# A change to a kernel

A Trainium2 kernel in Tile for eight cores. Each change is traced through the code before it is run; then its result is given, and at the end why.

## The inputs

From the reference program:

~~~python
kernel_name = 'mk_conv_preact_d2_conv_nchw128_fa776f'
_drawn_inputs = setup_float32
def setup_float32(seed: int = 0):
    np.random.seed(seed)
    _w = jnp.asarray
    def _rec_inputs():
        import jax
        import jax.numpy as jnp
        _gk = jax.random.key(0)
        x = -0.0003929 + 0.9999 * jax.random.normal(jax.random.fold_in(_gk, 1), (8, 128, 128, 128), jnp.float32)
        return x
    x = _rec_inputs()
    def _L0_conv_setup():
        import jax, jax.numpy as jnp
        import numpy as np
        HEADS = 4
        DIM_HEAD = 32
        DIM = 128
        HIDDEN = HEADS * DIM_HEAD
        key = jax.random.key(0)
        k1, k2, k3, k4 = jax.random.split(key, 4)
        B, C, H, W = (8, DIM, 128, 128)
        x = jax.random.normal(k1, (B, C, H, W), dtype=jnp.float32)
        w_qkv = jax.random.normal(k2, (3 * HIDDEN, DIM), dtype=jnp.float32) * (1.0 / np.sqrt(DIM))
        w_out = jax.random.normal(k3, (DIM, HIDDEN), dtype=jnp.float32) * (1.0 / np.sqrt(HIDDEN))
        b_out = jax.random.normal(k4, (DIM,), dtype=jnp.float32) * 0.01
        return {'x': x, 'w_qkv': w_qkv, 'w_out': w_out, 'b_out': b_out}
    _L0_conv_all = _L0_conv_setup()
    _L0_conv_in = {k: v for k, v in _L0_conv_all.items() if k in ('w_qkv', 'w_out', 'b_out', )}
    del _L0_conv_all
    def _L1_conv_setup():
        import jax, jax.numpy as jnp
        import numpy as np
        K = 3
        OUT = 128
        PAD = K // 2
        key = jax.random.key(0)
        k1, k2 = jax.random.split(key)
        x = jax.random.normal(k1, (32, 128, 56, 56), dtype=jnp.float32)
        weight = jax.random.normal(k2, (K * K * OUT, 128), dtype=jnp.float32) * 0.05
        return {'x': x, 'weight': weight}
    _L1_conv_all = _L1_conv_setup()
    _L1_conv_in = {k: v for k, v in _L1_conv_all.items() if k in ('weight', )}
    del _L1_conv_all
    return {
        "x": x,
        "L0_conv_w_qkv": _L0_conv_in["w_qkv"],
        "L0_conv_w_out": _L0_conv_in["w_out"],
        "L0_conv_b_out": _L0_conv_in["b_out"],
        "L1_conv_weight": _L1_conv_in["weight"],
    }
def setup_float32(seed=0):
    import zlib
    import numpy as np
    out = dict(_drawn_inputs(seed))
    spreads = {}
    factors = {'L0_conv_b_out': 6.295}
    for name, (base, spread) in spreads.items():
        noise = np.random.default_rng([zlib.crc32(name.encode()), seed]).standard_normal(out[name].shape)
        drawn = base * np.exp(spread * noise) if base else spread * noise
        out[name] = jnp.asarray(drawn.astype(out[name].dtype))
    for name, factor in factors.items():
        out[name] = (out[name] * factor).astype(out[name].dtype)
    return out
def setup_inputs():
    return {k: jnp.asarray(v).astype(jnp.bfloat16) for k, v in setup_float32(0).items()}
~~~

## The kernel

This version passes the check below. Lines that stand in the diff are not repeated here, as marked.

~~~python
# ... lines 1 to 22 stand in the diff
        a = ArmIdentity(k, n=128)
        if a.logical == want:
            return a
    raise AssertionError("no such core")
def kernel(tc, ins, outs):
    nc = tc.nc
    out = outs[0]
    x_in = ins["x"]
    wqkv, wout = ins["L0_conv_w_qkv"], ins["L0_conv_w_out"]
    bout, wconv = ins["L0_conv_b_out"], ins["L1_conv_weight"]
    eye = np.eye(128, dtype=np.float32)
# ... lines 34 to 284 stand in the diff
~~~

## The check

Each version is built for the chip and then run in the instruction-level simulator with its race detector on. The run must end, and the outputs must be finite and agree with the reference within bounds. A version can fail by a data race, a semaphore race, a deadlock, NaN or inf, wrong values, a read of memory that it has not written, or a refusal by the build. The simulator fills memory that was never written with NaN and refuses most reads of bytes that still belong to an earlier tile. Tile gives a tile its slot at its first write; tiles of one tag take their slots in the order in which the code first writes them, while other ready work may be reordered; a deadlock over slots is found when the kernel is built.

## Change 1, to the kernel above

~~~diff
--- before.py
+++ after.py
@@ -1,22 +1,27 @@
 import numpy as np
 import concourse.bass as bass
 import concourse.tile as tile
+from contextlib import ExitStack
 from concourse import mybir
-from concourse.libnrt import PhysicalAddress
+from concourse.libnrt import ArmIdentity
 from concourse.kernels.custom_comms.operand import get_peer_info
 F32 = mybir.dt.float32
 BF = mybir.dt.bfloat16
 ALU = mybir.AluOpType
 ACTF = mybir.ActivationFunctionType
 ENG = mybir.EngineType
+G = 4
+NR = G
+R = 128 // G
+PX = R * 128
+CR = 8
+NC = R // CR
+CPX = CR * 128
+NSLOT = 5
 HW = 16384
-NBLK = 128
-CH = 2048
-NCH = HW // CH
 def input_shard_spec():
-    return {"x": (("core_a", "core_b", "hbm"), None, None, None)}
+    return {}
 def _core_of_rank(arm, r):
-    from concourse.libnrt import ArmIdentity
     want = arm.logical - arm.logical % 8 + r
     base = int(arm) - int(arm) % 8
     for k in range(base, base + 8):
@@ -34,251 +39,386 @@
     ga = np.kron(np.eye(32, dtype=np.float32), np.full((4, 4), 0.25, np.float32))
     msk = np.kron(np.eye(4, dtype=np.float32), np.ones((32, 32), np.float32))
     consts = nc.inline_tensor(np.concatenate([eye, ga, msk], 1), name="consts_k")
-    pid_stage = nc.dram_tensor("stage_out", [8, 128, HW], BF)
-    from contextlib import ExitStack
+    edge = np.ones((8, 128, 4), np.float32)
+    for r in range(8):
+        edge[r, :, 0] = 0.0 if r % G == 0 else 1.0
+        edge[r, :, 1] = 0.0 if r % G == G - 1 else 1.0
+    edge[:, :, 2:4] = 1.0 - edge[:, :, 0:2]
+    edges = nc.inline_tensor(edge, name="edges_k")
+    pid = nc.partition_id()
+    h = pid % G
+    grp = pid // G
     es = ExitStack()
     with es:
         cst = es.enter_context(tc.sbuf_pool(name="cst", bufs=1))
         big = es.enter_context(tc.sbuf_pool(name="big", bufs=1))
-        sm = es.enter_context(tc.sbuf_pool(name="sm", bufs=1))
-        x = big.tile([128, HW], BF, name="x")
-        for j in range(NCH):
-            nc.sync.dma_start(out=x[:, j * CH:(j + 1) * CH],
-                              in_=x_in[0, :, j * 16:(j + 1) * 16, :].rearrange("c h w -> c (h w)"))
+        sm = es.enter_context(tc.sbuf_pool(name="sm", bufs=2))
+        ps = es.enter_context(tc.psum_pool(name="ps", bufs=1))
+        xs = []
+        for k in range(NR):
+            xk = big.tile([128, R + 2, 128], BF, name=f"x{k}")
+            xs.append(xk)
+        def load_x(k, parts):
+            n = R // parts
+            for j in range(parts):
+                nc.sync.dma_start(out=xs[k][:, 1 + j * n:1 + (j + 1) * n, :],
+                                  in_=x_in[bass.ds(grp * NR + k, 1), :, bass.ds(h * R + j * n, n), :].rearrange("b c h w -> c (b h) w"))
+        load_x(0, 4)
         ct = cst.tile([128, 384], F32, name="ct")
         nc.scalar.dma_start(out=ct[:], in_=consts[:, :])
         wq_l = cst.tile([128, 3, 128], BF, name="wq_l")
         nc.scalar.dma_start(out=wq_l[:], in_=wqkv[:, :].rearrange("(t d) c -> d t c", t=3))
+        ed = cst.tile([128, 4], F32, name="ed")
+        nc.scalar.dma_start(out=ed[:], in_=edges[bass.ds(pid, 1), :, :].rearrange("a p f -> p (a f)"))
+        load_x(1, 1)
         wo_l = cst.tile([128, 128], BF, name="wo_l")
         nc.scalar.dma_start(out=wo_l[:], in_=wout[:, :])
         bo = cst.tile([128, 1], BF, name="bo")
         nc.scalar.dma_start(out=bo[:], in_=bout[:].rearrange("(c o) -> c o", o=1))
         wc_l = cst.tile([128, 9, 128], BF, name="wc_l")
         nc.scalar.dma_start(out=wc_l[:], in_=wconv[:, :].rearrange("(t o) i -> o t i", t=9))
+        for k in range(2, NR):
+            load_x(k, 1)
+        for k in range(NR):
+            for (row, dst, mk) in (((h * R + 127) % 128, 0, 0), ((h * R + R) % 128, R + 1, 1)):
+                nc.sync.dma_start(out=xs[k][:, dst, :],
+                                  in_=x_in[bass.ds(grp * NR + k, 1), :, bass.ds(row, 1), :].rearrange("b c h w -> c (b h w)"))
         eyef, gaf, mskf = ct[:, 0:128], ct[:, 128:256], ct[:, 256:384]
         eyeb = cst.tile([128, 128], BF, name="eyeb")
         nc.vector.tensor_copy(out=eyeb[:], in_=eyef)
         onesf = cst.tile([128, 128], F32, name="onesf")
         nc.vector.memset(onesf[:], 1.0)
-        bof = cst.tile([128, 1], F32, name="bof")
-        nc.vector.tensor_copy(out=bof[:], in_=bo[:])
+        xTs = []
+        for i in range(2):
+            xt = big.tile([128, R, 130], BF, name=f"xT{i}")
+            nc.vector.memset(xt[:, :, 128:130], 1.0)
+            xTs.append(xt)
+        xTs = [xTs[k % 2] for k in range(NR)]
         wkT = cst.tile([128, 128], BF, name="wkT")
         wvT = cst.tile([128, 128], BF, name="wvT")
         woT = cst.tile([128, 128], BF, name="woT")
         wcT = cst.tile([128, 9, 128], BF, name="wcT")
-        xT = big.tile([128, NBLK, 130], BF, name="xT")
-        nc.gpsimd.memset(xT[:, :, 128:130], 1.0)
-        with tc.psum_pool(name="ps1", bufs=1) as ps1:
-            wt_ps = ps1.tile([128, 6, 128], BF, name="wt_ps", tag="tp", bufs=3)
+        ws = cst.tile([128, 9, 128], BF, name="ws")
+        bof = cst.tile([128, 1], F32, name="bof")
+        ex1 = [big.tile([128, G, 130], F32, name=f"exa{k}") for k in range(NR)]
+        ex2 = [big.tile([128, G, 130], F32, name=f"exb{k}") for k in range(NR)]
+        land = [big.tile([128, 7, CPX], BF, name=f"land{s}") for s in range(NSLOT)]
+        NSTEP = NR * NC
+        def weights_early():
+            wt_ps = ps.tile([128, 8, 128], BF, name="wt_ps", tag="wk", bufs=3)
             nc.tensor.transpose(wt_ps[:, 0], wq_l[:, 1], eyeb[:])
+            nc.vector.tensor_copy(out=wkT[:], in_=wt_ps[:, 0])
+        def weights_mid():
+            wt_ps = ps.tile([128, 8, 128], BF, name="wt_ps2", tag="wk", bufs=3)
             nc.tensor.transpose(wt_ps[:, 1], wq_l[:, 2], eyeb[:])
             nc.tensor.transpose(wt_ps[:, 2], wo_l[:], eyeb[:])
-            nc.vector.tensor_copy(out=wkT[:], in_=wt_ps[:, 0])
             nc.vector.tensor_copy(out=wvT[:], in_=wt_ps[:, 1])
             nc.vector.tensor_copy(out=woT[:], in_=wt_ps[:, 2])
-            gram = ps1.tile([128, 512], F32, name="gram")
-            for g in range(NBLK // 8):
-                tp = ps1.tile([128, 8, 128], BF, name="tp", tag="tp", bufs=3)
+            nc.vector.tensor_copy(out=bof[:], in_=bo[:])
+        def weights_late():
+            for q in range(3):
+                ctp = ps.tile([128, 8, 128], BF, name="ctp", tag="wk", bufs=3)
+                for t in range(3):
+                    nc.tensor.transpose(ctp[:, t], wc_l[:, q * 3 + t], eyeb[:])
+                nc.vector.tensor_copy(out=wcT[:, q * 3:(q + 1) * 3], in_=ctp[:, 0:3])
+            wr = cst.tile([128, 3, 3, 128], F32, name="wr")
+            wv4 = wcT[:].rearrange("p (a b) o -> p a b o", a=3)
+            for (ry, a0, a1) in ((0, 1, 2), (1, 0, 1), (2, 0, 1)):
+                nc.gpsimd.tensor_add(out=wr[:, ry], in0=wv4[:, a0], in1=wv4[:, a1])
+                if ry == 1:
+                    nc.gpsimd.tensor_add(out=wr[:, ry], in0=wr[:, ry], in1=wv4[:, 2])
+            ws4 = ws[:].rearrange("p (a b) o -> p a b o", a=3)
+            wtmp = cst.tile([128, 3, 128], F32, name="wtmp")
+            nc.gpsimd.tensor_add(out=ws4[:, :, 0], in0=wr[:, :, 1], in1=wr[:, :, 2])
+            nc.gpsimd.tensor_add(out=wtmp[:], in0=wr[:, :, 0], in1=wr[:, :, 1])
+            nc.gpsimd.tensor_copy(out=ws4[:, :, 2], in_=wtmp[:])
+            nc.gpsimd.tensor_add(out=ws4[:, :, 1], in0=wtmp[:], in1=wr[:, :, 2])
+        st = [dict() for _ in range(NR)]
+        def stage1(k):
+            gram = ps.tile([128, 512], F32, name="gram", tag="acc", bufs=2)
+            x, xT = xs[k], xTs[k]
+            for g in range(R // 8):
+                tp = ps.tile([128, 8, 128], BF, name="tp", tag="wk", bufs=3)
                 for b in range(8):
-                    blk = g * 8 + b
-                    nc.tensor.transpose(tp[:, b], x[:, blk * 128:(blk + 1) * 128], eyeb[:])
-                if g % 3 == 2:
+                    nc.tensor.transpose(tp[:, b], x[:, 1 + g * 8 + b, :], eyeb[:])
+                if g % 2 == 1:
                     nc.scalar.copy(out=xT[:, g * 8:(g + 1) * 8, 0:128], in_=tp[:])
                 else:
                     nc.vector.tensor_copy(out=xT[:, g * 8:(g + 1) * 8, 0:128], in_=tp[:])
                 for b in range(8):
                     blk = g * 8 + b
                     nc.tensor.matmul(gram[:, 0:129], lhsT=xT[:, blk, 0:128], rhs=xT[:, blk, 0:129],
-                                     start=(blk == 0), stop=(blk == NBLK - 1))
+                                     start=(blk == 0), stop=(blk == R - 1))
+            nc.vector.tensor_copy(out=ex1[k][:, 0, 0:129], in_=gram[:, 0:129])
+        def stats(k):
+            s = st[k]
+            gt = sm.tile([128, 129], F32, name="gt")
+            nc.vector.tensor_reduce(out=gt[:], in_=ex1[k][:, :, 0:129].rearrange("p g f -> p f g"),
+                                    axis=mybir.AxisListType.X, op=ALU.add)
             mE = sm.tile([128, 2], F32, name="mE")
-            nc.vector.tensor_scalar(out=mE[:, 0:1], in0=gram[:, 128:129], scalar1=1.0 / HW, scalar2=None, op0=ALU.mult)
+            nc.vector.tensor_scalar(out=mE[:, 0:1], in0=gt[:, 128:129], scalar1=1.0 / HW, scalar2=None, op0=ALU.mult)
             junk = sm.tile([128, 128], F32, name="junk")
-            nc.vector.tensor_tensor_reduce(out=junk[:], in0=gram[:, 0:128], in1=eyef, scale=1.0 / HW, scalar=0.0,
+            nc.vector.tensor_tensor_reduce(out=junk[:], in0=gt[:, 0:128], in1=eyef, scale=1.0 / HW, scalar=0.0,
                                            op0=ALU.mult, op1=ALU.add, accum_out=mE[:, 1:2])
-            g1p = ps1.tile([128, 512], F32, name="g1p", tag="misc", bufs=2)
+            g1p = ps.tile([128, 512], F32, name="g1p", tag="ms", bufs=1)
             nc.tensor.matmul(g1p[:, 0:2], lhsT=gaf, rhs=mE[:], start=True, stop=True)
             g1 = sm.tile([128, 2], F32, name="g1")
             nc.vector.tensor_copy(out=g1[:], in_=g1p[:, 0:2])
-            r1 = sm.tile([128, 1], F32, name="r1")
             gsq = sm.tile([128, 1], F32, name="gsq")
             nc.vector.tensor_mul(out=gsq[:], in0=g1[:, 0:1], in1=g1[:, 0:1])
-            nc.vector.scalar_tensor_tensor(out=r1[:], in0=g1[:, 1:2], scalar=1e-5, in1=gsq[:], op0=ALU.add, op1=ALU.subtract)
-            nc.scalar.activation(out=r1[:], in_=r1[:], func=ACTF.Sqrt)
-            nc.vector.reciprocal(out=r1[:], in_=r1[:])
+            ve = sm.tile([128, 1], F32, name="ve")
+            nc.vector.scalar_tensor_tensor(out=ve[:], in0=g1[:, 1:2], scalar=1e-5, in1=gsq[:], op0=ALU.add, op1=ALU.subtract)
+            ln = sm.tile([128, 1], F32, name="ln")
+            nc.scalar.activation(out=ln[:], in_=ve[:], func=ACTF.Ln)
+            r1 = sm.tile([128, 1], F32, name="r1")
+            nc.scalar.activation(out=r1[:], in_=ln[:], func=ACTF.Exp, scale=-0.5)
             wkTs = sm.tile([128, 128], BF, name="wkTs")
             nc.vector.tensor_scalar(out=wkTs[:], in0=wkT[:], scalar1=r1[:], scalar2=None, op0=ALU.mult)
+            s.update(gt=gt, mE=mE, g1=g1, r1=r1, wkTs=wkTs)
+        def stats_late(k):
+            s = st[k]
+            mE, g1, r1, gt = s["mE"], s["g1"], s["r1"], s["gt"]
             dg = sm.tile([128, 3, 128], F32, name="dg")
             nc.vector.tensor_scalar(out=dg[:, 0], in0=eyef, scalar1=mE[:, 0:1], scalar2=None, op0=ALU.mult)
             nc.vector.tensor_scalar(out=dg[:, 1], in0=eyef, scalar1=g1[:, 0:1], scalar2=None, op0=ALU.mult)
             nc.vector.tensor_scalar(out=dg[:, 2], in0=eyef, scalar1=r1[:], scalar2=None, op0=ALU.mult)
-            bcp = ps1.tile([128, 512], F32, name="bcp", tag="misc", bufs=2)
+            bcp = ps.tile([128, 512], F32, name="bcp", tag="ms", bufs=1)
             nc.tensor.matmul(bcp[:, 0:384], lhsT=onesf[:], rhs=dg[:].rearrange("p a b -> p (a b)"), start=True, stop=True)
             g1bc = sm.tile([128, 128], F32, name="g1bc")
-            nc.vector.tensor_copy(out=g1bc[:], in_=bcp[:, 128:256])
+            nc.scalar.copy(out=g1bc[:], in_=bcp[:, 128:256])
             wqs = sm.tile([128, 128], BF, name="wqs")
             nc.vector.tensor_tensor(out=wqs[:], in0=wq_l[:, 0], in1=bcp[:, 256:384], op=ALU.mult)
             covx = sm.tile([128, 130], F32, name="covx")
-            nc.vector.tensor_scalar(out=junk[:], in0=bcp[:, 0:128], scalar1=mE[:, 0:1], scalar2=None, op0=ALU.mult)
-            nc.vector.scalar_tensor_tensor(out=covx[:, 0:128], in0=gram[:, 0:128], scalar=1.0 / HW, in1=junk[:],
+            junk2 = sm.tile([128, 128], F32, name="junk2")
+            nc.vector.tensor_scalar(out=junk2[:], in0=bcp[:, 0:128], scalar1=mE[:, 0:1], scalar2=None, op0=ALU.mult)
+            nc.vector.scalar_tensor_tensor(out=covx[:, 0:128], in0=gt[:, 0:128], scalar=1.0 / HW, in1=junk2[:],
                                            op0=ALU.mult, op1=ALU.subtract)
             nc.vector.tensor_sub(out=covx[:, 128:129], in0=mE[:, 0:1], in1=g1[:, 0:1])
             nc.vector.tensor_copy(out=covx[:, 129:130], in_=g1[:, 0:1])
             gb = sm.tile([128, 1], F32, name="gb")
             nc.vector.tensor_add(out=gb[:], in0=g1[:, 0:1], in1=bof[:])
-        with tc.psum_pool(name="ps2", bufs=1) as ps2:
-            for q in range(3):
-                ctp = ps2.tile([128, 3, 128], BF, name="ctp", tag="ctp", bufs=1)
-                for t in range(3):
-                    nc.tensor.transpose(ctp[:, t], wc_l[:, q * 3 + t], eyeb[:])
-                nc.vector.tensor_copy(out=wcT[:, q * 3:(q + 1) * 3], in_=ctp[:])
-            pacc = ps2.tile([128, 512], F32, name="pacc")
-            eT = big.tile([128, NBLK, 128], BF, name="eT")
-            for g in range(NBLK // 4):
-                kp = ps2.tile([128, 4, 128], F32, name="kp", tag="kp", bufs=4)
+            s.update(g1bc=g1bc, wqs=wqs, covx=covx, gb=gb)
+        def stage2(k):
+            x, xT = xs[k], xTs[k]
+            wkTs = st[k]["wkTs"]
+            pacc = ps.tile([128, 512], F32, name="pacc", tag="acc", bufs=2)
+            eT = big.tile([128, R, 128], BF, name="eT", bufs=2)
+            for g in range(R // 4):
+                kp = ps.tile([128, 4, 128], F32, name="kp", tag="wk", bufs=3)
                 for b in range(4):
-                    blk = g * 4 + b
-                    nc.tensor.matmul(kp[:, b], lhsT=x[:, blk * 128:(blk + 1) * 128], rhs=wkTs[:], start=True, stop=True)
+                    nc.tensor.matmul(kp[:, b], lhsT=x[:, 1 + g * 4 + b, :], rhs=wkTs[:], start=True, stop=True)
                 nc.scalar.activation(out=eT[:, g * 4:(g + 1) * 4], in_=kp[:], func=ACTF.Exp)
                 for b in range(4):
                     blk = g * 4 + b
                     nc.tensor.matmul(pacc[:, 0:129], lhsT=eT[:, blk], rhs=xT[:, blk, 0:129],
-                                     start=(blk == 0), stop=(blk == NBLK - 1))
+                                     start=(blk == 0), stop=(blk == R - 1))
+            nc.vector.tensor_copy(out=ex2[k][:, 0, 0:129], in_=pacc[:, 0:129])
+        def chain(k):
+            s = st[k]
+            g1bc, wqs, covx, gb, r1 = s["g1bc"], s["wqs"], s["covx"], s["gb"], s["r1"]
+            def mt(n, dt=F32):
+                return ps.tile([128, n], dt, name="mp", tag="ms", bufs=1)
             P = sm.tile([128, 129], F32, name="P")
-            nc.vector.tensor_copy(out=P[:], in_=pacc[:, 0:129])
-        ws = cst.tile([128, 9, 128], BF, name="ws")
-        wr = cst.tile([128, 3, 3, 128], F32, name="wr")
-        wv4 = wcT[:].rearrange("p (a b) o -> p a b o", a=3)
-        for (ry, a0, a1) in ((0, 1, 2), (1, 0, 1), (2, 0, 1)):
-            nc.vector.tensor_add(out=wr[:, ry], in0=wv4[:, a0], in1=wv4[:, a1])
-            if ry == 1:
-                nc.vector.tensor_add(out=wr[:, ry], in0=wr[:, ry], in1=wv4[:, 2])
-        ws4 = ws[:].rearrange("p (a b) o -> p a b o", a=3)
-        wtmp = cst.tile([128, 3, 128], F32, name="wtmp")
-        nc.vector.tensor_add(out=ws4[:, :, 0], in0=wr[:, :, 1], in1=wr[:, :, 2])
-        nc.vector.tensor_add(out=wtmp[:], in0=wr[:, :, 0], in1=wr[:, :, 1])
-        nc.vector.tensor_copy(out=ws4[:, :, 2], in_=wtmp[:])
-        nc.vector.tensor_add(out=ws4[:, :, 1], in0=wtmp[:], in1=wr[:, :, 2])
-        wp = sm.tile([128, 9, 128], BF, name="wp")
-        bias9 = sm.tile([128, 9], F32, name="bias9")
-        with tc.psum_pool(name="ps3", bufs=1) as ps3:
+            nc.vector.tensor_reduce(out=P[:], in_=ex2[k][:, :, 0:129].rearrange("p g f -> p f g"),
+                                    axis=mybir.AxisListType.X, op=ALU.add)
             rS = sm.tile([128, 1], F32, name="rS")
             nc.vector.reciprocal(out=rS[:], in_=P[:, 128:129])
             pn = sm.tile([128, 128], BF, name="pn")
             nc.vector.scalar_tensor_tensor(out=pn[:], in0=P[:, 0:128], scalar=rS[:], in1=g1bc[:], op0=ALU.mult, op1=ALU.subtract)
-            pnTp = ps3.tile([128, 128], BF, name="pnTp", tag="m", bufs=2)
+            pnTp = mt(128, BF)
             nc.tensor.transpose(pnTp[:], pn[:], eyeb[:])
             pnT = sm.tile([128, 128], BF, name="pnT")
             nc.vector.tensor_scalar(out=pnT[:], in0=pnTp[:], scalar1=r1[:], scalar2=None, op0=ALU.mult)
-            cxp = ps3.tile([128, 128], F32, name="cxp", tag="m", bufs=2)
+            cxp = mt(128)
             nc.tensor.matmul(cxp[:], lhsT=pnT[:], rhs=wvT[:], start=True, stop=True)
             cx = sm.tile([128, 128], BF, name="cx")
             nc.vector.tensor_tensor(out=cx[:], in0=cxp[:], in1=mskf, op=ALU.mult)
-            up = ps3.tile([128, 128], F32, name="up", tag="m", bufs=2)
+            up = mt(128)
             nc.tensor.matmul(up[:], lhsT=cx[:], rhs=wqs[:], start=True, stop=True)
             u = sm.tile([128, 128], BF, name="u")
             nc.vector.tensor_copy(out=u[:], in_=up[:])
-            mp = ps3.tile([128, 2, 128], F32, name="mp", tag="m", bufs=2)
-            nc.tensor.matmul(mp[:, 0], lhsT=u[:], rhs=woT[:], start=True, stop=True)
-            nc.tensor.matmul(mp[:, 1], lhsT=woT[:], rhs=u[:], start=True, stop=True)
+            mp = mt(256)
+            nc.tensor.matmul(mp[:, 0:128], lhsT=u[:], rhs=woT[:], start=True, stop=True)
+            nc.tensor.matmul(mp[:, 128:256], lhsT=woT[:], rhs=u[:], start=True, stop=True)
             aT = sm.tile([128, 128], F32, name="aT")
-            nc.vector.tensor_add(out=aT[:], in0=mp[:, 0], in1=eyef)
+            nc.vector.tensor_add(out=aT[:], in0=mp[:, 0:128], in1=eyef)
             a = sm.tile([128, 128], F32, name="a")
-            nc.vector.tensor_add(out=a[:], in0=mp[:, 1], in1=eyef)
+            nc.vector.tensor_add(out=a[:], in0=mp[:, 128:256], in1=eyef)
             ab = sm.tile([128, 128], BF, name="ab")
             nc.scalar.copy(out=ab[:], in_=a[:])
-            acp = ps3.tile([128, 130], F32, name="acp", tag="m", bufs=2)
+            acp = mt(130)
             nc.tensor.matmul(acp[:], lhsT=aT[:], rhs=covx[:], start=True, stop=True)
             s2 = sm.tile([128, 2], F32, name="s2")
             vc = sm.tile([128, 1], F32, name="vc")
-            nc.vector.tensor_tensor_reduce(out=junk[:], in0=acp[:, 0:128], in1=a[:], scale=1.0, scalar=0.0,
+            junk3 = sm.tile([128, 128], F32, name="junk3")
+            nc.vector.tensor_tensor_reduce(out=junk3[:], in0=acp[:, 0:128], in1=a[:], scale=1.0, scalar=0.0,
                                            op0=ALU.mult, op1=ALU.add, accum_out=vc[:])
             nc.vector.tensor_add(out=s2[:, 0:1], in0=acp[:, 128:129], in1=gb[:])
             nc.vector.scalar_tensor_tensor(out=s2[:, 1:2], in0=s2[:, 0:1], scalar=s2[:, 0:1], in1=vc[:], op0=ALU.mult, op1=ALU.add)
-            g2p = ps3.tile([128, 2], F32, name="g2p", tag="m", bufs=2)
+            bp = sm.tile([128, 1], F32, name="bp")
+            nc.vector.tensor_sub(out=bp[:], in0=gb[:], in1=acp[:, 129:130])
+            g2p = mt(2)
             nc.tensor.matmul(g2p[:], lhsT=gaf, rhs=s2[:], start=True, stop=True)
             g2 = sm.tile([128, 2], F32, name="g2")
             nc.vector.tensor_copy(out=g2[:], in_=g2p[:])
+            gsq = sm.tile([128, 1], F32, name="gsq2")
+            nc.vector.tensor_mul(out=gsq[:], in0=g2[:, 0:1], in1=g2[:, 0:1])
+            ve = sm.tile([128, 1], F32, name="ve2")
+            nc.vector.scalar_tensor_tensor(out=ve[:], in0=g2[:, 1:2], scalar=1e-5, in1=gsq[:], op0=ALU.add, op1=ALU.subtract)
+            ln = sm.tile([128, 1], F32, name="ln2")
+            nc.scalar.activation(out=ln[:], in_=ve[:], func=ACTF.Ln)
             r2 = sm.tile([128, 1], F32, name="r2")
-            nc.vector.tensor_mul(out=gsq[:], in0=g2[:, 0:1], in1=g2[:, 0:1])
-            nc.vector.scalar_tensor_tensor(out=r2[:], in0=g2[:, 1:2], scalar=1e-5, in1=gsq[:], op0=ALU.add, op1=ALU.subtract)
-            nc.scalar.activation(out=r2[:], in_=r2[:], func=ACTF.Sqrt)
-            nc.vector.reciprocal(out=r2[:], in_=r2[:])
+            nc.scalar.activation(out=r2[:], in_=ln[:], func=ACTF.Exp, scale=-0.5)
             ar = sm.tile([128, 128], BF, name="ar")
             nc.vector.tensor_scalar(out=ar[:], in0=a[:], scalar1=r2[:], scalar2=None, op0=ALU.mult)
-            bp = sm.tile([128, 1], F32, name="bp")
-            nc.vector.tensor_sub(out=bp[:], in0=gb[:], in1=acp[:, 129:130])
             beta = sm.tile([128, 1], BF, name="beta")
             nc.vector.scalar_tensor_tensor(out=beta[:], in0=bp[:], scalar=g2[:, 0:1], in1=r2[:], op0=ALU.subtract, op1=ALU.mult)
+            wp = sm.tile([128, 9, 128], BF, name="wp")
             wcf = wcT[:].rearrange("p t o -> p (t o)")
             wpf = wp[:].rearrange("p t o -> p (t o)")
-            for q in range(3):
-                wpp = ps3.tile([128, 384], F32, name="wpp", tag="wpp", bufs=3)
+            for q in (1, 0, 2):
+                wpp = ps.tile([128, 384], F32, name="wpp", tag="wk", bufs=3)
                 if q != 1:
                     nc.tensor.matmul(wpp[:], lhsT=ar[:], rhs=wcf[:, q * 384:(q + 1) * 384], start=True, stop=True)
+                    nc.vector.tensor_copy(out=wpf[:, q * 384:(q + 1) * 384], in_=wpp[:])
                 else:
-                    for s in range(3):
-                        nc.tensor.matmul(wpp[:, s * 128:(s + 1) * 128], lhsT=ar[:],
-                                         rhs=wcf[:, 384 + s * 128:512 + s * 128], start=True, stop=(s != 1))
-                        if s == 1:
+                    for t in range(3):
+                        nc.tensor.matmul(wpp[:, t * 128:(t + 1) * 128], lhsT=ar[:],
+                                         rhs=wcf[:, 384 + t * 128:512 + t * 128], start=True, stop=(t != 1))
+                        if t == 1:
                             nc.tensor.matmul(wpp[:, 128:256], lhsT=ab[:], rhs=eyeb[:], start=False, stop=True)
-                if q == 1:
                     nc.scalar.copy(out=wpf[:, q * 384:(q + 1) * 384], in_=wpp[:])
-                else:
-                    nc.vector.tensor_copy(out=wpf[:, q * 384:(q + 1) * 384], in_=wpp[:])
-            b9p = ps3.tile([128, 9], F32, name="b9p", tag="m", bufs=2)
+            b9p = mt(9)
             for t in range(9):
                 nc.tensor.matmul(b9p[:, t:t + 1], lhsT=ws[:, t], rhs=beta[:], start=True, stop=True)
-            nc.vector.tensor_scalar(out=bias9[:], in0=b9p[:], scalar1=bp[:], scalar2=None, op0=ALU.add)
-        y = big.tile([128, HW], BF, name="y")
-        x3 = x[:].rearrange("p (h w) -> p h w", w=128)
-        y3 = y[:].rearrange("p (h w) -> p h w", w=128)
-        with tc.psum_pool(name="ps4", bufs=4) as ps4:
-            for t in range(16):
-                cp = ps4.tile([128, 8, 128], F32, name="cp")
-                for half in range(2):
-                    r0 = t * 8 + half * 4
-                    first = True
-                    taps = [(0, 0)] + [(dy, dx) for dy in (-1, 0, 1) for dx in (-1, 0, 1) if (dy, dx) != (0, 0)]
-                    for k, (dy, dx) in enumerate(taps):
-                        ra, rb = max(r0, -dy), min(r0 + 4, 128 - dy)
-                        ca, cb = max(0, -dx), min(128, 128 - dx)
-                        nc.tensor.matmul(cp[:, ra - t * 8:rb - t * 8, ca:cb],
-                                         lhsT=wp[:, (dy + 1) * 3 + dx + 1],
-                                         rhs=x3[:, ra + dy:rb + dy, ca + dx:cb + dx],
-                                         start=(k == 0), stop=(k == 8))
-                segs = [(0, 8, 1)]
-                if t == 0:
-                    segs = [(0, 1, 0), (1, 8, 1)]
-                if t == 15:
-                    segs = [(0, 7, 1), (7, 8, 2)]
+            b9 = sm.tile([128, 3, 3], F32, name="b9")
+            nc.vector.tensor_scalar(out=b9[:], in0=b9p[:].rearrange("p (a b) -> p a b", a=3), scalar1=bp[:], scalar2=None, op0=ALU.add)
+            bd = sm.tile([128, 3, 3], F32, name="bd")
+            for (ry, col) in ((0, 2), (2, 3)):
+                nc.vector.tensor_sub(out=bd[:, ry], in0=b9[:, ry], in1=b9[:, 1])
+                nc.vector.scalar_tensor_tensor(out=bd[:, ry], in0=bd[:, ry], scalar=ed[:, col:col + 1], in1=b9[:, 1],
+                                               op0=ALU.mult, op1=ALU.add)
+            nc.vector.tensor_copy(out=bd[:, 1], in_=b9[:, 1])
+            rb = sm.tile([128, 3, 128], F32, name="rb")
+            nc.scalar.copy(out=rb[:, :, 1:127], in_=bd[:, :, 1:2].to_broadcast([128, 3, 126]))
+            nc.scalar.copy(out=rb[:, :, 0:1], in_=bd[:, :, 0:1])
+            nc.scalar.copy(out=rb[:, :, 127:128], in_=bd[:, :, 2:3])
+            nc.vector.tensor_scalar(out=xs[k][:, 0, :], in0=xs[k][:, 0, :], scalar1=ed[:, 0:1], scalar2=None, op0=ALU.mult)
+            nc.vector.tensor_scalar(out=xs[k][:, R + 1, :], in0=xs[k][:, R + 1, :], scalar1=ed[:, 1:2], scalar2=None, op0=ALU.mult)
+            s.update(wp=wp, rb=rb)
+        ys = {}
+        taps = [(0, 0)] + [(dy, dx) for dy in (-1, 0, 1) for dx in (-1, 0, 1) if (dy, dx) != (0, 0)]
+        def conv(k, c):
+            wp, rb = st[k]["wp"], st[k]["rb"]
+            x = xs[k]
+            y = big.tile([128, CPX], BF, name="y", bufs=4)
+            ys[k, c] = y
+            y3 = y[:].rearrange("p (h w) -> p h w", w=128)
+            for t in range(CR // 4):
+                r0 = c * CR + t * 4
+                cp = ps.tile([128, 4, 128], F32, name="cp", tag="cv", bufs=2)
+                for i, (dy, dx) in enumerate(taps):
+                    ca, cb = max(0, -dx), min(128, 128 - dx)
+                    nc.tensor.matmul(cp[:, :, ca:cb], lhsT=wp[:, (dy + 1) * 3 + dx + 1],
+                                     rhs=x[:, 1 + r0 + dy:5 + r0 + dy, ca + dx:cb + dx],
+                                     start=(i == 0), stop=(i == 8))
+                segs = [(0, 4, 1)]
+                if r0 == 0:
+                    segs = [(0, 1, 0), (1, 4, 1)]
+                elif r0 == R - 4:
+                    segs = [(0, 3, 1), (3, 4, 2)]
                 for (a0, a1, ry) in segs:
-                    for (c0, c1, rx) in ((0, 1, 0), (1, 127, 1), (127, 128, 2)):
-                        o = y3[:, t * 8 + a0:t * 8 + a1, c0:c1]
-                        i = cp[:, a0:a1, c0:c1]
-                        bcol = bias9[:, ry * 3 + rx:ry * 3 + rx + 1]
-                        if t % 2 == 0:
-                            nc.scalar.activation(out=o, in_=i, func=ACTF.Identity, bias=bcol)
-                        else:
-                            nc.vector.tensor_scalar(out=o, in0=i, scalar1=bcol, scalar2=None, op0=ALU.add)
-        with tc.collective(replica_groups=[list(range(8))], shared_outs=[pid_stage[:, :, :]], sems=8) as cc:
+                    nc.vector.tensor_tensor(out=y3[:, t * 4 + a0:t * 4 + a1, :], in0=cp[:, a0:a1, :],
+                                            in1=rb[:, ry:ry + 1, :].to_broadcast([128, a1 - a0, 128]), op=ALU.add)
+        def send_ex(cc, ex, k, sem):
+            for arm in tc.SwitchCoreId([ENG.Pool], n=128):
+                rank = arm.logical % 8
+                for j in range(1, G):
+                    peer = get_peer_info(arm.pa, _core_of_rank(arm, rank ^ j).pa)
+                    cc.remote_dma(ex[k][:, j, 0:129], ex[k][:, 0, 0:129], remote_sem=cc.sems[sem],
+                                  pid=peer.peer_pid, routing_id=peer.peer_routing_id, dma_engine_mask=peer.peer_dma_mask)
+            n = 16 * (min(G, 4) - 1) + (32 if G == 8 else 0)
+            cc.wait_inc(cc.sems[sem], n, acquire=[ex[k][:, 1:G, :]])
+        def step_no(k, c):
+            return k * NC + c
+        def out_rows(img, hh, c):
+            r0 = hh * R + c * CR
+            return out[img, :, r0:r0 + CR, :].rearrange("c h w -> c (h w)")
+        def send_y(cc, k, c):
+            s = step_no(k, c)
+            slot = s % NSLOT
+            y = ys[k, c]
             for arm in tc.SwitchCoreId([ENG.Pool, ENG.SP], n=128):
                 rank = arm.logical % 8
-                dst = _core_of_rank(arm, 0)
                 if rank != 0:
-                    peer = get_peer_info(arm.pa, dst.pa)
-                    for j in range(NCH):
-                        cc.remote_dma(pid_stage[rank, :, j * CH:(j + 1) * CH], y[:, j * CH:(j + 1) * CH],
-                                      remote_sem=cc.sems[j], pid=peer.peer_pid, routing_id=peer.peer_routing_id,
-                                      dma_engine_mask=peer.peer_dma_mask)
+                    peer = get_peer_info(arm.pa, _core_of_rank(arm, 0).pa)
+                    if s >= NSLOT:
+                        cc.wait_inc(cc.sems[CRED + s % NCRED], 16 if rank < 4 else 8, block_collective=True)
+                    cc.remote_dma(land[slot][:, rank - 1, :], y[:], remote_sem=cc.sems[OUT + slot],
+                                  pid=peer.peer_pid, routing_id=peer.peer_routing_id, dma_engine_mask=peer.peer_dma_mask)
                 else:
-                    cc.wait_entry_barrier(synchronizes=[])
-                    for j in range(NCH):
-                        nc.sync.dma_start(out=out[0, :, j * 16:(j + 1) * 16, :].rearrange("c h w -> c (h w)"),
-                                          in_=y[:, j * CH:(j + 1) * CH])
-                    tot = sum(get_peer_info(_core_of_rank(arm, r).pa, arm.pa).peer_dma_mask.bit_count() for r in range(1, 8))
-                    for j in range(NCH):
-                        cc.wait_inc(cc.sems[j], tot, acquire=[pid_stage[:, :, j * CH:(j + 1) * CH]])
-                        for r in range(1, 8):
-                            nc.sync.dma_start(
-                                out=out[r, :, j * 16:(j + 1) * 16, :].rearrange("c h w -> c (h w)"),
-                                in_=pid_stage[r, :, j * CH:(j + 1) * CH])
+                    nc.sync.dma_start(out=out_rows(k, 0, c), in_=y[:])
+                    cc.wait_inc(cc.sems[OUT + slot], 3 * 16 + 4 * 8, acquire=[land[slot][:, :, :]])
+                    for r in range(1, 8):
+                        nc.sync.dma_start(out=out_rows((r // G) * NR + k, r % G, c), in_=land[slot][:, r - 1, :])
+        def credit(cc, s):
+            slot = s % NSLOT
+            for arm in tc.SwitchCoreId([ENG.Pool], n=128):
+                if arm.logical % 8 == 0:
+                    for r in range(1, 8):
+                        peer = get_peer_info(arm.pa, _core_of_rank(arm, r).pa)
+                        cc.remote_sem_update(cc.sems[CRED + s % NCRED], pid=peer.peer_pid, routing_id=peer.peer_routing_id,
+                                             dma_engine_mask=peer.peer_dma_mask, release=[land[slot][:, :, :]])
+        NCRED = 2
+        E1, E2 = 0, NR
+        OUT = 2 * NR
+        CRED = OUT + NSLOT
+        allbuf = [e[:, :, :] for e in ex1 + ex2 + land]
+        with tc.collective(replica_groups=[list(range(8))], shared_outs=allbuf, sems=CRED + NCRED) as cc:
+            weights_early()
+            stage1(0)
+            send_ex(cc, ex1, 0, E1)
+            stage1(1)
+            send_ex(cc, ex1, 1, E1 + 1)
+            stats(0)
+            stage2(0)
+            send_ex(cc, ex2, 0, E2)
+            weights_mid()
+            stats_late(0)
+            stats(1)
+            stage2(1)
+            send_ex(cc, ex2, 1, E2 + 1)
+            weights_late()
+            chain(0)
+            stage1(2)
+            send_ex(cc, ex1, 2, E1 + 2)
+            steps = [(k, c) for k in range(NR) for c in range(NC)]
+            extra = {}
+            for k in range(1, NR):
+                extra.setdefault((k - 1, 0), []).append(("late", k))
+                extra.setdefault((k - 1, 1), []).append(("chain", k))
+                if k + 1 < NR:
+                    extra.setdefault((k - 1, 2), []).append(("s2", k + 1))
+                if k + 2 < NR:
+                    extra.setdefault((k - 1, 3), []).append(("s1", k + 2))
+            for (k, c) in steps:
+                conv(k, c)
+                for what, kk in extra.get((k, c), []):
+                    if what == "late":
+                        stats_late(kk)
+                    if what == "chain":
+                        chain(kk)
+                    if what == "s2":
+                        stats(kk)
+                        stage2(kk)
+                    if what == "s1":
+                        stage1(kk)
+                s = step_no(k, c)
+                if s >= NSLOT:
+                    credit(cc, s)
+                send_y(cc, k, c)
+                for what, kk in extra.get((k, c), []):
+                    if what == "s2":
+                        send_ex(cc, ex2, kk, E2 + kk)
+                    if what == "s1":
+                        send_ex(cc, ex1, kk, E1 + kk)
~~~

### Trace

1. Hunk list.
 - Header: adds `G=4, NR=4, R=32, PX, CR=8, NC=4, CPX=1024, NSLOT=5`; drops the sharding of `x`.
 - Setup: `stage_out` goes. `edges_k` and `pid/h/grp` come in, with four `xs` strips of [128,34,128], halo loads, two `xT`, `ex1/ex2`, and five `land` slots. One PSUM pool has tags `wk` (3), `acc` (2), `ms` (1), `cv` (2).
 - Compute: split into `stage1`, `stats`, `stats_late`, `stage2`, `chain`, `conv`; rsqrt becomes Ln then Exp with scale -0.5.
 - Communication: `send_ex` on sems 0..7, `send_y` on OUT 8..12, credits on CRED 13..14, with the weights, stage, stats, `chain` and `conv` functions all called inside `tc.collective`.

2. Indices. `x_in[bass.ds(grp * NR + k, 1), ...]` with pid 0..7 gives images 0..3 for cores 0..3 and 4..7 for cores 4..7. Rows are `h*32 + j*n`. The strip of core r is written by `out_rows((r // G) * NR + k, r % G, c)`; r=5, k=2, c=3 gives image 6, rows 56..63. This agrees with what core 5 computed, provided `partition_id` equals `arm.logical % 8`, which no printed line states.

3. Halo rows. h=0 loads row 127 into strip row 0, and h=3 loads row 0 into strip row 33. Both are finite and are multiplied by `ed[:, 0:1]` or `ed[:, 1:2]`, which is 0 there. That multiply is in `chain(k)`, before `conv(k, ...)`. `stage1` and `stage2` read rows 1..32 only. All 34 rows have a writer.

4. Conv bounds. Last trip c=3, t=1: r0=28, dy=1 reads strip rows 30..33, inside 34. The centre tap comes first with `start=(i == 0)` over all 4x128 fp32, which is 2048 B, one bank. Partial-column taps then accumulate on set bits. The bias at the first row is `bd[:,0] = (b9_0-b9_1)*ed2 + b9_1`, so only true image edges take the edge bias; core 1 gets b9_1.

5. PSUM. 3+2+1+2 = 8 tiles; the largest is [128,8,128] bf16 = 2048 B, so 8 banks exactly. Is an open accumulation damaged by another start? `gram` and `pacc` each own a bank in `acc`. In `wpp` the t=1 start is followed at once by the `ab` matmul onto the same columns, before t=2 clears the bits. As the Trainium skill states, a later start clears bits and not data, so that sum is kept.

6. Slot deadlock on `ms`, one buffer. In `chain`, `acp` is read by `junk3`, `s2` and `bp`, all written before `g2p = mt(2)`; `bp` was moved ahead for this. `mp` is read by `aT` and `a` before `acp`. `bcp` has its three readers in `stats_late`. No tile is needed after its successor is asked for. `wk` tiles are likewise drained in their own loop trip.

7. Slot deadlock on `sm`, two buffers. `wp(2)` comes at step (1,1) and needs `wp(0)`, last read by conv(0,3), earlier. `r1(2)` is written in stats(2) at (0,2) over `r1(0)`, last read in chain(0). `gt(3)` at (1,2) reuses `gt(1)`, last read in stats_late(1) at (0,0). `rb(2)` follows `wp`. Every reuse lies after the last reader in code order.

8. Shared `xT`: stage1(2) overwrites `xT0` after stage2(0); stage1(3) at (0,3) overwrites `xT1` after stage2(1). The ones columns 128:130 are written once and never overwritten, since copies write 0:128.

9. SBUF bytes per partition.
 - big: xs 4x8704=34816, xT 2x8320=16640, ex 8x2080=16640, land 5x14336=71680, eT 2x8192=16384, y 4x2048=8192; sum 164352.
 - cst: 1536+768+32+256+32+2304+256+512+768+2304+2304+32+4608+1536 = 17248.
 - sm, with 32-byte padding: about 12800 a set (wp 2304, dg 1536, rb 1536, sixteen 512-class or 256-class tiles and small ones), twice 25600.
 - Total 207200. The Trainium skill's SBUF page gives about 208 KiB usable, 212992. About 5.7 KiB remain, so it fits.

10. Statistics exchange. Rank r writes `ex[k][:, j]` on rank r^j, so the receiver's slot j comes only from its own rank^j. Slot 0 is local. The reduce reads 0:129 of four slots, all written. Each k has its own sem, used once: no reuse. n = 16*3 = 48. Does each peer post 16? The mask lines are not printed; the constant matches `3 * 16 + 4 * 8` and the credit's `16 if rank < 4 else 8`. No printed line contradicts it.

11. Output slots. Steps s=0..15. Step 0: slot 0, no credit, ranks 1..7 send, core 0 waits for 80. Step 5: slot 0 again. Core 0 runs `credit(cc, 5)` with `release=[land[slot]...]`, which orders it after the seven reads of step 0's land; senders wait before writing. So neither `land` nor OUT+0 is reused early. Step 15: slot 0, credit 15, consumed. Credits 5..15 are each sent once and awaited once.

12. Can the two credit sems mix, credit s+2 arriving before a sender has met wait s? Core 0 reaches credit(s+2) in code order after `wait_inc` on OUT of step s and of s+1. Step s's wait needs every sender's y(s), and each sender issued that after its wait for credit s. So for s=5: sender wait 5, send 5, core 0 wait 5, then credit 7. This holds if the waits and credits keep code order on Pool, listed in both `SwitchCoreId` calls. Were the wait put on SP only, credit 7 would depend on land reads of step 2 alone and could arrive early; the engine choice of `wait_inc` is not printed. This is the softest point.

13. Circular waits across cores? Every core runs the same sequence: at (0,2), send_y(2) then send_ex(ex2,2). A sender's conv(s) needs y(s-4) sent, which needs credit s-4, which needs core 0's reads of step s-9. All arrows point to earlier steps. After entry, the exchange of group 4..7 never waits on core 0 except through those credits.

14. The removed `cc.wait_entry_barrier` stood on rank 0, which sent nothing. Now every rank sends in `send_ex`, before any land traffic. A peer's entry precedes the remote writes in the same way as the senders of the passing code; whether `remote_dma` waits for entry itself is unprinted, though ranks 1..7 there used no explicit call.

15. Operand legality. GpSimd adds take `wcT`, `wr`, `wtmp`, `ws`, all SBUF. Vector ops have at most one PSUM input (`cp` with `rb`, `acp` with `a`, `bcp` with `wq_l`). Narrow writes to PSUM come only from transposes with 128-element runs. Ln takes variance plus 1e-5, positive; exp(-0.5 ln) is the needed rsqrt, and both functions share a set.

16. Values. Gram sums of 4096 positions over four cores, scaled by 1/16384, give whole-image moments; `P` is the sum of four partial numerators with the denominator in column 128. The algebra after that is unchanged apart from fp32 order, the rsqrt through Ln and Exp, and the edge bias and halo rows weighted by `ed`.

17. Weighing. No certain fault appears. The riskiest new access is the reuse of `land[slot]` and its credit, closed by `release=[land[slot][:, :, :]]` and the sender's `wait_inc` on `CRED + s % NCRED`. The remaining doubt is a credit-sem mix, or a hang from a wrong mask count. The version is expected to pass.

Verdict before the run: it passes the check (chance of passing: 66 in 100).

### Result

The version failed with a semaphore race.

~~~text
concourse.bass_interp.WorkerRaceCondition: Worker process crashed during simulation: 2 (exit code 1), 3 (exit code 1), 4 (exit code 1), 8 (exit code 1)
Worker 2 raised bass_rust.SemaphoreRace: core 0 (I-6766) increments semaphore 115:collective_14_88 from 16 to 32 and is ordered neither after Pool (I-49052)'s wait for it >= 16 nor after core 0 (I-5266) (incremented it to 16), which that wait counted: on hardware it may land first and be what that wait saw instead.
(The other workers' errors are in this exception's `raised`, and on stderr.)
~~~

## Trying a fix

Worker 2's message: core 0's increment from 16 to 32 follows neither the Pool wait for >= 16 nor the increment it counted. With `NCRED = 2`, which the change added, CRED is 13, so collective_14 is likely slot 14, first used by credits 5 and 7. Step 12 orders credit 7 through the `wait_inc` of step 5, but that line executes nothing; only reads of its own slot wait. Credit 7 therefore follows the reads of step 2, but not the arrivals of step 5. A repair must order each reuse after the sender's previous wait, or after the increment that it counted. With `NCRED = NSLOT` the next user of credit s's semaphore is s+5: wait s, send y(s), core 0's reads of that `land` slot, credit s+5 through `release=`. The OUT slots already have that distance, and E1 and E2 slots are used once.

~~~diff
--- before.py
+++ after.py
@@ -370,5 +370,5 @@
                         cc.remote_sem_update(cc.sems[CRED + s % NCRED], pid=peer.peer_pid, routing_id=peer.peer_routing_id,
                                              dma_engine_mask=peer.peer_dma_mask, release=[land[slot][:, :, :]])
-        NCRED = 2
+        NCRED = NSLOT
         E1, E2 = 0, NR
         OUT = 2 * NR
~~~

Credits s and s+5 share a semaphore, and credit s+5 waits for reads of data sent after wait s, so every reuse is ordered. The collective takes 18 semaphores instead of 15; no buffer grows and no wait is added. What remains is a fault that the early stop hid: the unequal arm totals of 16 and 8, a wrong value at a strip edge, or a late hang. Chance of passing: 80 in 100.

The patched version passed the check.

The run confirms that with five credit semaphores the check passes; the patched version was not run on a chip. The patch cures the reuse and keeps the change, at the price of three more semaphores. "only reads of its own slot wait" is too narrow: under `acquire=`, later writes of that slot wait too. By the code, `block_collective=True` on core 0's OUT wait would also order the credits, but would hold its later Pool signals.

## Why change 1 failed

The message itself states the rule: an increment that a wait did not count must be ordered after the wait, or after the increments that it counted. Before the change there were no credits. Each of the eight semaphores served one column chunk of `pid_stage`, was waited for once, at the full total, and was never reused.

Credits 5 and 7 both go out from core 0's Pool. Issue order does not settle which lands first, and that is what the message reports. If they issue in the code's order, slot 0 is already read when credit 7 leaves, so a wait 5 met by credit 7 would let no sender overwrite unread data. No printed line settles that order, and this was not run on a chip.

The trace in hindsight. Step 12 asked the right question and closed it wrongly. The sender's `wait_inc` carries `block_collective=True`; core 0's `cc.wait_inc(cc.sems[OUT + slot], 3 * 16 + 4 * 8, acquire=[land[slot][:, :, :]])` does not. That difference stands in the printed lines.

The step's fallback was nearer: it saw that credit 7 might "depend on land reads of step 2 alone", but tied this to core 0's wait being put on SP instead of Pool. Without `block_collective=True` that wait holds neither engine. Setting `s % NCRED` beside `s % NSLOT` shows the gap: the release covers slot 2, while the shared count needs evidence about slot 0. In the patched version both indices turn over together.

Step 17 then cited the release and the sender's wait as closing lines, though neither orders credit 7 after wait 5. Step 11's account of `land` reuse takes it that wait 5 counts credit 5; the release orders credit 5 after the reads of step 0, but nothing there keeps credit 7 from meeting that wait. A slip without effect stands in step 9: the `sm` pool has seventeen tiles of its 512 and 256 classes, not sixteen, though its total of 12800 is right.

To carry over. When credits for a ring of slots reuse a semaphore, check that each credit is ordered after the receiver's previous wait on that same semaphore, or after the increments which that wait counted; a `wait_inc` on `cc.sems` without `block_collective=True` does not by itself order a later credit that releases another buffer.
